# Transformer layer: block-sparse grouped attention, then norms and a LoRA-expert feed-forward

A Trainium2 kernel in raw Bass, and a series of changes to it. Each change is traced through the code, then its result is given.

The kernel runs three phases, `project`, `attend` and `finish`, each with one instruction stream per engine and ordering by explicit semaphores, many of which start with a `CREDIT`. `project` normalises and transposes token groups, multiplies by `wqk` and `wv`, applies the rotary table and stores split queries and keys and the values. `attend` walks units of 512 queries: PE issues `scores` one step ahead of `context`, ACT takes the exponentials, and between them PE places chunks of maximum work for later units into six slots per step, as computed by `interleave`. DVE reduces each chunk from one of two `ps_max` banks; when a unit's chunks are done, PE turns its negated maxima into a row (`turn_row`), ACT moves it and SP puts it in place for that unit's `scores`. `finish` does the dense layer, the norms, the router and the feed-forward per tile.

## The inputs

The reference program's inputs, by name, type and shape:

~~~text
L0_attn_hidden_states: float32 [2, 2048, 1024]
L0_attn_w_qkv: float32 [1536, 1024]
L0_attn_b_qkv: float32 [1536]
L0_attn_w_dense: float32 [1024, 1024]
L0_attn_b_dense: float32 [1024]
L0_ffn_W_base: float32 [1024, 1024]
L0_ffn_b_base: float32 [1024]
L0_ffn_W_router: float32 [8, 1024]
L0_ffn_A: float32 [8, 16, 1024]
L0_ffn_B: float32 [8, 1024, 16]
~~~

## The kernel

This version passes the check below. Parts that the changes do not touch are left out, as marked.

~~~python
from contextlib import ExitStack
import numpy as np
import concourse.bass as bass
from concourse import mybir
F32 = mybir.dt.float32
F32R = mybir.dt.float32r
BF16 = mybir.dt.bfloat16
ALU = mybir.AluOpType
ACT = mybir.ActivationFunctionType
AX = mybir.AxisListType
P = 128
BATCH, SEQ, HID = 2, 2048, 1024
HEADS, GROUPS = 32, 8
HD = HID // HEADS
QPG = HEADS // GROUPS
EXPERTS, RANK = 8, 16
ER = EXPERTS * RANK
KC = HID // P
TG = 512
NTG = BATCH * SEQ // TG
TPG = TG // P
UPB = SEQ // TG
QK_TILES = GROUPS + GROUPS * HD // P
BLOCK, LOCAL, VERT = 64, 16, 8
BPT = P // BLOCK
LT = LOCAL // BPT
EPS = 1e-5
SM_SCALE = 1.0 / HD
NEG = -1.0e30
CREDIT = 16
def max_segments(tile):
    end = (tile + 1) * P
    if tile < LT:
        start, pieces = 0, []
        while end - start > 0:
            width = (end - start) % 512 or 512
            pieces.append((start, width))
            start += width
        return pieces
    start = (tile - LT) * P + BLOCK
    return [(start, BLOCK)] + [(start + BLOCK + i * 512, 512) for i in range(2)]
def has_vertical(tile):
    return tile > (VERT - 1) // BPT + LT
def edge_is_vertical(tile):
    return (BPT * (tile - LT) + 2) % VERT == 0
def steps_of(unit):
    first = unit * TPG
    last = first + TPG - 1
    steps = []
    for key in range(0, last + 1):
        lo = max(key, first)
        full = min(key + LT - 1, last)
        start = (lo - first) * P
        mid = max(full - first + 1, 0) * P if full >= lo else start
        end = mid
        if first <= key + LT <= last:
            end = mid + (P if edge_is_vertical(key + LT) else BLOCK)
        if (BPT * key + 2) % VERT == 0 and has_vertical(last) and key + LT < last:
            end = TG
        if end > start:
            steps.append((key, start, mid, end))
    steps.sort(key=lambda s: (s[0] != first, s[0]))
    assert steps[0][1] == 0 and steps[0][2] == TG
    return steps
def bank_width(tile, seg):
    width = max_segments(tile)[seg][1]
    return width + BLOCK if seg == 0 and has_vertical(tile) else width
SLOTS = 6
def interleave(steps, chunks):
    LEAD, FIXED_STEP, FIXED_CHUNK = 0.44, 250, 60
    places, now = [], 0
    for u in range(UPB):
        for s, (_, start, _, end) in enumerate(steps[u]):
            span = end - start + FIXED_STEP
            places += [(now + span * slot / SLOTS, u, s, slot) for slot in range(SLOTS)]
            now += span
    cost = [bank_width(u * TPG + tl, seg) + FIXED_CHUNK for u in range(UPB) for tl, _, seg in chunks[u]]
    order = [(u, c) for u in range(UPB) for c in range(len(chunks[u]))]
    slots = [[[[] for _ in range(SLOTS)] for _ in steps[u]] for u in range(UPB)]
    rows = [{} for _ in range(UPB)]
    first, spent = [], 0
    waiting = []
    def place(time):
        wrap = time < 0
        time += now if wrap else 0
        index = next(i for i, p in enumerate(places) if p[0] >= time or i == len(places) - 1)
        return wrap, places[index][1:]
    for (u, c), width in zip(order, cost):
        time = (spent / sum(cost) - LEAD) * now
        spent += width
        wrap, (pu, ps, slot) = place(time)
        slots[pu][ps][slot].append((u + (UPB if wrap else 0), c))
        if c == len(chunks[u]) - 1:
            waiting.append((time + now / 60, u))
        if wrap:
            first.append(("chunk", u, c))
    both = [(time - now, u, s, slot, True) for time, u, s, slot in places] + [(*p, False) for p in places]
    for time, unit in waiting:
        _, u, s, _, wrap = next(p for p in both if p[0] >= time and p[3] == 0 and p[2] + 1 < len(steps[p[1]]))
        assert s not in rows[u]
        rows[u][s] = unit + (UPB if wrap else 0)
    base = [sum(len(c) for c in chunks[:u]) for u in range(UPB)]
    base += [base[u] + sum(len(c) for c in chunks) for u in range(UPB)]
    for u in range(UPB):
        for s in rows[u]:
            later = [x for pu in range(u, UPB) for ps in range(s if pu == u else 0, len(steps[pu]))
                     for sl in slots[pu][ps] for x in sl]
            later = later or [(x[0] + UPB, x[1]) for x in slots[0][0][0]]
            unit, c = later[0]
            rows[u][s] = (rows[u][s], base[unit] + c)
    turned = sorted((r[0] - UPB, r[1] - base[UPB]) for row in rows for r in row.values() if r[0] >= UPB)
    for unit, count in reversed(turned):
        at = [i for i, e in enumerate(first) if e[0] == "chunk" and base[e[1]] + e[2] == count]
        first.insert(at[0] if at else len(first), ("row", unit, count))
    return slots, rows, first
def project(nc, x, w_qk, b_qk, w_v, b_v, rope, ident, q_hi, q_lo, k_hi, k_lo, v_out):
    with ExitStack() as ctx:
        sb = lambda name, shape, dt=F32: ctx.enter_context(nc.sbuf_tensor(name, shape, dt))
        ps = lambda name: ctx.enter_context(nc.psum_tensor(name, [P, 512], F32))
        sem = lambda name: ctx.enter_context(nc.semaphore(name))
        wqk = sb("wqk", [P, KC, QK_TILES * P])
        wv = sb("wv", [P, KC, GROUPS * HD])
        bqk = sb("bqk", [P, QK_TILES])
        bv = sb("bv", [P, GROUPS * HD])
        idn = sb("idn_p", [P, P])
        xin = sb("xin", [P, TPG, HID])
        stats = sb("stats_p", [P, TPG, 2, 6])
# ... lines 128 to 131 left out
        xn = [sb(f"xn{i}", [P, HID]) for i in range(2)]
        x_t = [sb(f"x_t{i}", [P, KC, TG]) for i in range(2)]
        cos_sin = [sb(f"cos_sin{i}", [P, 2, TG]) for i in range(2)]
        raw = [sb(f"raw{i}", [P, TG]) for i in range(2)]
        swapped = [sb(f"swapped{i}", [P, TG]) for i in range(2)]
        with_cos = [sb(f"with_cos{i}", [P, TG]) for i in range(2)]
        with_sin = [sb(f"with_sin{i}", [P, TG]) for i in range(2)]
        turned = [sb(f"turned{i}", [P, TG]) for i in range(2)]
        hi = [sb(f"hi{i}", [P, TG], F32R) for i in range(2)]
        lo = [sb(f"lo{i}", [P, TG], F32R) for i in range(2)]
        v_sb = [sb(f"v_sb{i}", [P, GROUPS * HD]) for i in range(2)]
        ps_t = [ps(f"ps_t{i}") for i in range(2)]
        ps_qk = [ps(f"ps_qk{i}") for i in range(4)]
        ps_v = [ps(f"ps_v{i}") for i in range(2)]
        passed = sem("passed_p")
        weights_in = sem("weights_in")
        consts_in = sem("consts_in")
        wv_in = sem("wv_in")
        x_in = [sem(f"x_in{t}") for t in range(TPG)]
        rope_in = [sem(f"rope_in{i}") for i in range(2)]
        stats_done = sem("stats_done")
        aggr_done = sem("aggr_done")
        eps_done = sem("eps_done")
        rstd_done = sem("rstd_done")
        xn_done = sem("xn_done")
        tr_done = sem("tr_done")
        xt_done = sem("xt_done")
        qk_done = sem("qk_done")
        raw_done = sem("raw_done")
        swap_done = sem("swap_done")
        cos_done = sem("cos_done")
        sin_done = sem("sin_done")
        turned_done = sem("turned_done")
        hi_done = sem("hi_done")
        lo_done = sem("lo_done")
        vps_done = sem("vps_done")
        v_done = sem("v_done")
        qk_stored = [sem(f"qk_stored{i}") for i in range(2)]
        v_stored = [sem(f"v_stored{i}") for i in range(2)]
        def x_tile(n, t):
            return x[bass.ds((n * TPG + t) * P, P), :]
        def table_loads(n, j):
            return (n - j) * 8 + 16
        NORM_AT = [1, 3, 5, 7]
        MOVE_AT = [2, 4, 6, 8]
        LAST = NTG - 1
        def loop_groups(eng, body):
            with eng.Fori(0, NTG // 2 - 1) as i:
                for j in range(2):
                    body(i * 2 + j, j, False)
            for j in range(2):
                body(NTG - 2 + j, j, j == 1)
        block = ctx.enter_context(nc.Block())
        @block.sync
        def _(sp):
            for i in range(2):
                sp.sem_inc(qk_stored[i], CREDIT * 4)
                sp.sem_inc(v_stored[i], CREDIT)
            sp.dma_start(idn[:], ident).then_inc(consts_in, 16)
            for t in range(TPG):
                sp.dma_start(xin[:, t, :], x_tile(0, t)).then_inc(x_in[t], 16)
            sp.dma_start(bqk[:], b_qk).then_inc(consts_in, 16)
            sp.dma_start(bv[:], b_v.partition_broadcast(P)).then_inc(consts_in, 16)
            for k in range(KC):
                sp.dma_start(wqk[:, k, :], w_qk[k * P:(k + 1) * P, :]).then_inc(weights_in, 16)
            sp.dma_start(cos_sin[0][:], rope[0]).then_inc(rope_in[0], 16)
            sp.dma_start(wv[:], w_v.rearrange("(k p) n -> p k n", p=P)).then_inc(wv_in, 16)
            for t in range(TPG):
                sp.wait_ge(xn_done, t + 1)
                sp.dma_start(xin[:, t, :], x_tile(1, t)).then_inc(x_in[t], 16)
            def body(n, j, last):
                if not last:
                    sp.dma_start(cos_sin[1 - j][:], rope[bass.ds(n + 1, 1)].rearrange("o p a s -> (o p) a s")
                                 ).then_inc(rope_in[1 - j], 16)
                for r in range(QK_TILES):
                    m = n * QK_TILES + r
                    sp.wait_ge(lo_done, m + 1 + CREDIT)
                    for part, (dq, dk) in ((hi, (q_hi, k_hi)), (lo, (q_lo, k_lo))):
                        if r < GROUPS:
                            dst = dq[bass.ds(n * GROUPS + r, 1)].rearrange("o p s -> (o p) s")
                        else:
                            dst = dk[bass.ds(n * 2 + (r - GROUPS), 1)].rearrange("o p s -> (o p) s")
                        sp.dma_start(dst.bitcast(F32), part[r % 2][:].bitcast(F32)
                                     ).then_inc(qk_stored[r % 2], 16)
                    if r in MOVE_AT and not last and not (isinstance(n, int) and n + 2 > LAST):
                        t = MOVE_AT.index(r)
                        sp.wait_ge(xn_done, (n + 1) * TPG + t + 1)
                        sp.dma_start(xin[:, t, :], x_tile(n + 2, t)).then_inc(x_in[t], 16)
                for t in range(TPG):
                    sp.wait_ge(v_done, n * TPG + t + 1 + CREDIT)
                    sp.dma_start(v_out[bass.ds((n * TPG + t) * P, P), :], v_sb[t % 2][:]
                                 ).then_inc(v_stored[t % 2], 16)
            loop_groups(sp, body)
            for i in range(2):
                sp.wait_ge(qk_stored[i], CREDIT * 4 + NTG * QK_TILES * 16)
                sp.wait_ge(v_stored[i], CREDIT + NTG * TPG // 2 * 16)
        @block.gpsimd
        def _(pool):
            pool.sem_inc(sin_done, CREDIT)
            pool.memset(minus_half[:], -0.5).then_inc(rstd_done, 1)
            def group_rstd(n):
                pool.wait_ge(eps_done, n + 1)
                if isinstance(n, int) and n == 0:
                    pool.wait_ge(rstd_done, 1)
                pool.tensor_tensor(rstd[:], var_eps[:], minus_half[:], ALU.pow).then_inc(rstd_done, 1)
            group_rstd(0)
            def body(n, j, last):
                pool.wait_ge(rope_in[j], table_loads(n, j))
                if not last:
                    group_rstd(n + 1)
                for r in range(QK_TILES):
                    m = n * QK_TILES + r
                    pool.wait_ge(swap_done, m + 1)
                    pool.wait_ge(turned_done, m - 1 + CREDIT)
                    pool.tensor_tensor(with_sin[r % 2][:], swapped[r % 2][:], cos_sin[j][:, 1, :],
                                       ALU.mult).then_inc(sin_done, 1)
            loop_groups(pool, body)
        @block.scalar
        def _(act):
            act.sem_inc(raw_done, CREDIT)
            act.sem_inc(xt_done, CREDIT)
            def move(n, t, buf):
                for half in range(2):
                    act.wait_ge(tr_done, (n * TPG + t) * 2 + half + 1)
                    act.activation(x_t[buf][:, half * 4:half * 4 + 4, t * P:(t + 1) * P],
                                   ps_t[half][:].rearrange("p (k s) -> p k s", k=4),
                                   ACT.Copy).then_inc(xt_done, 1)
            act.wait_ge(consts_in, 48)
            for t in range(TPG):
                move(0, t, 0)
            def body(n, j, last):
                def split_hi(r):
                    m = n * QK_TILES + r
                    act.wait_ge(turned_done, m + 1 + CREDIT)
                    act.wait_ge(qk_stored[r % 2], (n * (QK_TILES // 2) + r // 2) * 32 + CREDIT * 4)
                    act.activation(hi[r % 2][:], turned[r % 2][:], ACT.Copy,
                                   scale=SM_SCALE if r < GROUPS else 1.0).then_inc(hi_done, 1)
                for r in range(QK_TILES + 2):
                    if r < QK_TILES:
                        m = n * QK_TILES + r
                        act.wait_ge(qk_done, m + 1)
                        act.wait_ge(cos_done, m - 1 + CREDIT)
                        act.activation(raw[r % 2][:], ps_qk[(j * QK_TILES + r) % 4][:], ACT.Identity,
                                       bias=bqk[:, r:r + 1]).then_inc(raw_done, 1)
                    if r >= 2:
                        split_hi(r - 2)
                    if r in MOVE_AT and not last:
                        move(n + 1, MOVE_AT.index(r), 1 - j)
            loop_groups(act, body)
        @block.vector
        def _(dve):
# ... lines 283 to 310 left out
            def body(n, j, last):
                dve.wait_ge(rope_in[j], table_loads(n, j))
                if not last:
                    group_stats(n + 1)
                for r in range(QK_TILES + 3):
                    if r < QK_TILES:
                        m = n * QK_TILES + r
                        dve.wait_ge(raw_done, m + 1 + CREDIT)
                        dve.wait_ge(sin_done, m - 1 + CREDIT)
                        dve.sem_inc(passed, 1)
                        dve.stream_shuffle(swapped[r % 2][:], raw[r % 2][:],
                                           [(i + HD // 2) % HD for i in range(HD)]).then_inc(swap_done, 1)
                        dve.wait_ge(turned_done, m - 1 + CREDIT)
                        dve.tensor_tensor(with_cos[r % 2][:], raw[r % 2][:], cos_sin[j][:, 0, :],
                                          ALU.mult).then_inc(cos_done, 1)
                    if r >= 3:
                        q = r - 3
                        dve.wait_ge(hi_done, n * QK_TILES + q + 1)
                        dve.scalar_tensor_tensor(lo[q % 2][:], turned[q % 2][:],
                                                 SM_SCALE if q < GROUPS else 1.0,
                                                 hi[q % 2][:].bitcast(F32), op0=ALU.mult,
                                                 op1=ALU.subtract).then_inc(lo_done, 1)
                    if 1 <= r <= QK_TILES:
                        m = n * QK_TILES + r - 1
                        dve.wait_ge(cos_done, m + 1 + CREDIT)
                        dve.wait_ge(sin_done, m + 1 + CREDIT)
                        dve.wait_ge(lo_done, m - 1 + CREDIT)
                        dve.tensor_tensor(turned[(r - 1) % 2][:], with_cos[(r - 1) % 2][:],
                                          with_sin[(r - 1) % 2][:], ALU.add).then_inc(turned_done, 1)
                    if r in NORM_AT and not last:
                        normalise(n + 1, NORM_AT.index(r))
                for t in range(TPG):
                    dve.wait_ge(vps_done, n * TPG + t + 1)
                    dve.wait_ge(v_stored[t % 2], (n * 2 + t // 2) * 16 + CREDIT)
                    dve.tensor_tensor(v_sb[t % 2][:], ps_v[t % 2][:, 0:GROUPS * HD], bv[:],
                                      ALU.add).then_inc(v_done, 1)
            loop_groups(dve, body)
        @block.tensor
        def _(pe):
            def transposes(n, t):
                pe.wait_ge(xn_done, n * TPG + t + 1)
                for half in range(2):
                    pe.wait_ge(xt_done, (n * TPG + t - 1) * 2 + half + 1 + CREDIT)
                    for c in range(4):
                        k = half * 4 + c
                        last = pe.transpose(ps_t[half][:, c * P:(c + 1) * P],
                                            xn[t % 2][:, k * P:(k + 1) * P], idn[:])
                    last.then_inc(tr_done, 1)
            pe.wait_ge(consts_in, 48)
            for t in range(TPG):
                transposes(0, t)
            pe.wait_ge(weights_in, KC * 16)
            pe.wait_ge(wv_in, 16)
            def body(n, j, last):
                pe.wait_ge(xt_done, (n + 1) * TPG * 2 + CREDIT)
                for r in range(QK_TILES):
                    m = n * QK_TILES + r
                    pe.wait_ge(raw_done, m - 3 + CREDIT)
                    for k in range(KC):
                        mm = pe.matmul(ps_qk[(j * QK_TILES + r) % 4][:], wqk[:, k, r * P:(r + 1) * P],
                                       x_t[j][:, k, :], start=(k == 0), stop=(k == KC - 1))
                    mm.then_inc(qk_done, 1)
                    if r in MOVE_AT and not last:
                        transposes(n + 1, MOVE_AT.index(r))
                for t in range(TPG):
                    pe.wait_ge(v_done, n * TPG + t - 1 + CREDIT)
                    for k in range(KC):
                        mm = pe.matmul(ps_v[t % 2][:, 0:GROUPS * HD], x_t[j][:, k, t * P:(t + 1) * P],
                                       wv[:, k, :], start=(k == 0), stop=(k == KC - 1))
                    mm.then_inc(vps_done, 1)
            loop_groups(pe, body)
def attend(nc, masks, ident, q_hi, q_lo, k_hi, k_lo, v_in, o_out, sum_out, finish_weights):
    STEPS = [steps_of(u) for u in range(UPB)]
    NS = [len(s) for s in STEPS]
    CHUNKS = [[(tl, h, c) for h in range(QPG) for tl in range(TPG)
               for c in range(len(max_segments(u * TPG + tl)))] for u in range(UPB)]
    NCH = [len(c) for c in CHUNKS]
    UNITS = 2 * UPB
    step0 = [sum(NS[w % UPB] for w in range(u)) for u in range(UNITS + 1)]
    chunk0 = [sum(NCH[w % UPB] for w in range(u)) for u in range(UNITS + 1)]
    fixes = [[s for s in STEPS[u] if s[0] >= u * TPG or s[3] > s[2]] for u in range(UPB)]
    fix0 = [sum(len(fixes[w % UPB]) * QPG for w in range(u)) for u in range(UNITS + 1)]
    BODY_STEPS, BODY_CHUNKS, BODY_FIXES = step0[-1], chunk0[-1], fix0[-1]
    assert BODY_STEPS % 2 == 0 and all(n % 2 == 0 for n in NCH)
    BODIES = BATCH * GROUPS // 2
    with ExitStack() as ctx:
        sb = lambda name, shape, dt=F32: ctx.enter_context(nc.sbuf_tensor(name, shape, dt))
        ps = lambda name: ctx.enter_context(nc.psum_tensor(name, [P, 512], F32))
        sem = lambda name: ctx.enter_context(nc.semaphore(name))
# ... lines 400 to 406 left out
        o_sb = [sb(f"o_sb{i}", [P, 2, TG]) for i in range(2)]
        idn = sb("idn_a", [P, P])
        idn_bf = sb("idn_bf", [P, P], BF16)
        mask_f = sb("mask_f", [P, P + BLOCK])
        mask_bf = sb("mask_bf", [P, P + BLOCK], BF16)
        ps_max = [ps(f"ps_max{i}") for i in range(2)]
        ps_s = [ps(f"ps_s{h}") for h in range(QPG)]
        ps_o = [ps(f"ps_o{i}") for i in range(2)]
        passed = sem("passed_a")
        consts_in = sem("consts_in_a")
# ... lines 417 to 472 left out
        def _(sp):
            for i in range(2):
                sp.sem_inc(row_in[i], CREDIT)
                sp.sem_inc(o_stored[i], CREDIT)
            sp.dma_start(idn[:], ident).then_inc(consts_in, 16)
            sp.dma_start(mask_f[:], masks).then_inc(consts_in, 16)
            def put_row(u, n):
# ... lines 480 to 498 left out
            def body(n, last):
                for u in range(UNITS):
                    if not (last and u + 3 >= UNITS):
                        sp.wait_ge(scores_done, (n * BODY_STEPS + step0[u]) * QPG + CREDIT)
                        load_q(sp, n + (u + 3) // UNITS, (u + 3) % UNITS)
                    if u == UPB and not last:
                        sp.wait_ge(pv_done, (n * BODY_STEPS + step0[UPB]) * 2 + CREDIT)
                        load_kv(sp, n + 1, 0)
                    if u > 0:
                        store_o(n, u - 1)
                    for unit, _ in rows_in(u, last).values():
                        put_row(unit, n)
                store_o(n, UNITS - 1)
                if not last:
                    load_kv(sp, n + 1, 1)
# ... lines 514 to 517 left out
        def _(pool):
            for j in range(2):
                pool.memset(v1[j][:, :, HD:2 * HD], 1.0).then_inc(ones_set, 1)
            def body(n, last):
                for u in range(UNITS):
                    for s, (key, start, mid, end) in enumerate(STEPS[u % UPB]):
                        step = step0[u] + s
                        if (key, start, mid, end) not in fixes[u % UPB]:
                            continue
                        for h in range(QPG):
                            pool.wait_ge(exp_done, (n * BODY_STEPS + step) * QPG + h + 1)
                            pool.sem_inc(passed, 1)
                            p = probs[step % 2][h]
                            if key >= (u % UPB) * TPG:
                                pool.affine_select(out=p[:, start:start + P], in_=p[:, start:start + P],
                                                   compare_op=ALU.is_ge, fill=0.0, base=0,
                                                   pattern=[[1, P]], channel_multiplier=-1
                                                   ).then_inc(fix_done, 1)
                            else:
                                pool.affine_select(out=p[:, mid:end], in_=p[:, mid:end],
                                                   compare_op=ALU.is_ge, fill=0.0, base=-BLOCK,
                                                   pattern=[[0, end - mid]], channel_multiplier=1
                                                   ).then_inc(fix_done, 1)
            loop_bodies(pool, body)
        @block.scalar
        def _(act):
            act.sem_inc(row_done, CREDIT)
            act.sem_inc(o_done, CREDIT)
            for dst, src in finish_weights:
                act.dma_start(dst, src).then_inc(weights3_in, 16)
            def row(u, n, bank):
                act.wait_ge(rowt_done, n * UNITS + u + 1)
                act.wait_ge(row_in[u % 2], (n * (UNITS // 2) + u // 2) * 16 + CREDIT)
# ... lines 551 to 560 left out
            def body(n, last):
                for u in range(UNITS):
                    turned = rows_in(u, last)
                    for s, (key, start, mid, end) in enumerate(STEPS[u % UPB]):
                        step = step0[u] + s
                        for h in range(QPG):
                            if h % 2 == 0:
                                act.wait_ge(pv_done, (n * BODY_STEPS + step - 2) * 2 + h // 2 + 1 + CREDIT)
                            act.wait_ge(scores_done, (n * BODY_STEPS + step) * QPG + h + 1 + CREDIT)
                            act.activation(probs[step % 2][h][:, start:end], ps_s[h][:, start:end],
                                           ACT.Exp).then_inc(exp_done, 1)
                            if h == 0 and s - 1 in turned:
                                unit, count = turned[s - 1]
                                row(unit, n, count % 2)
                            if s == 0 and u > 0 and h % 2:
                                out(u - 1, n, h // 2)
                out(UNITS - 1, n, 0)
                out(UNITS - 1, n, 1)
            loop_bodies(act, body)
            act.wait_ge(weights3_in, 16 * len(finish_weights))
        @block.vector
        def _(dve):
            dve.sem_inc(reduced, CREDIT)
            dve.sem_inc(neg_done, CREDIT)
            dve.wait_ge(consts_in, 32)
            dve.tensor_copy(idn_bf[:], idn[:]).then_inc(consts_bf, 1)
            dve.tensor_copy(mask_bf[:], mask_f[:]).then_inc(consts_bf, 1)
            for j in range(2):
                dve.memset(kp[j][3 * HD:3 * HD + 1, :].bitcast(F32), 1.0).then_inc(ones_set, 1)
            def maxima(u, n, c):
# ... lines 591 to 598 left out
                if c == NCH[u % UPB] - 1:
# ... lines 600 to 602 left out
                    dve.tensor_reduce(neg_max[u % 2][:], part_max[:, :, 0:n_seg], AX.X, ALU.max,
                                      negate=True).then_inc(neg_done, 1)
            for what, unit, c in first:
                if what == "chunk":
                    maxima(unit, 0, c)
            def body(n, last):
                for u in range(UNITS):
                    for unit, c in chunks_in(u, last):
                        maxima(unit, n, c)
            loop_bodies(dve, body)
        @block.tensor
        def _(pe):
            pe.sem_inc(scores_done, CREDIT)
            pe.sem_inc(pv_done, CREDIT)
            def chunk(u, c, n, row_unit):
# ... lines 618 to 646 left out
                if diag:
                    mm = pe.matmul(bank[:, width - P:width], idn_bf[:], mask_bf[:, 0:P],
                                   start=False, stop=True)
                mm.then_inc(chunk_done, 1)
            def turn_row(u, n, count, last):
                pe.wait_ge(neg_done, n * UNITS + u + 1 + CREDIT)
                pe.wait_ge(reduced, n * BODY_CHUNKS + (min(count, BODY_CHUNKS + 1) if last else count)
                           - 1 + CREDIT)
                pe.transpose(ps_max[count % 2][0:QPG * TPG, 0:P], neg_max[u % 2][:], idn[:]
# ... lines 656 to 666 left out
            def context(u, s, h, n):
# ... lines 668 to 681 left out
                if h % 2:
                    mm.then_inc(pv_done, 1)
            pe.wait_ge(consts_bf, 2)
            pe.wait_ge(ones_set, 4)
# ... lines 686 to 696 left out
            def body(n, last):
                row_unit = row_before
                for u in range(UNITS):
                    turned = rows_in(u, last)
                    for s in range(NS[u % UPB]):
                        for half in range(2):
                            for h in (half * 2, half * 2 + 1):
                                if s + 1 < NS[u % UPB]:
                                    scores(u, s + 1, h, n)
                                elif not (last and u + 1 == UNITS):
                                    scores(u + 1, 0, h, n)
                                if h == 0 and s in turned:
                                    row_unit = turned[s][0]
                                    turn_row(row_unit, n, turned[s][1], last)
                                row_unit = chunks(u, slots[u % UPB][s][half * 3 + h % 2], n, last, row_unit)
                            context(u, s, half * 2, n)
                            context(u, s, half * 2 + 1, n)
                            row_unit = chunks(u, slots[u % UPB][s][half * 3 + 2], n, last, row_unit)
                assert last or row_unit == row_before
# ... lines 716 to 723 left out
def finish(nc, weights, x, b_dense, b_base, rev_index, ident, o_in, sum_in, inv_dram, out):
    w_dense, w_base, w_ra, b_lora = weights
    with ExitStack() as ctx:
        sb = lambda name, shape, dt=F32: ctx.enter_context(nc.sbuf_tensor(name, shape, dt))
        ps = lambda name, width=512: ctx.enter_context(nc.psum_tensor(name, [P, width], F32))
        sem = lambda name: ctx.enter_context(nc.semaphore(name))
# ... lines 730 to 783 left out
        NT = NTG * TPG
        def loop_tiles(eng, body):
            with eng.Fori(0, NTG - 1) as n:
                for t in range(TPG):
                    body(n, t, NT)
            for t in range(TPG):
                body(NTG - 1, t, TPG - 1 - t)
        block = ctx.enter_context(nc.Block())
        @block.sync
        def _(sp):
            sp.dma_start(inv[0][:].rearrange("p k s -> p (k s)"),
                         sum_in.rearrange("b h s -> (b h s)").rearrange("(p n) -> p n", p=P)
                         ).then_inc(sums_in, 16)
            sp.dma_start(idn[:], ident).then_inc(consts_in, 16)
            sp.dma_start(bd[:], b_dense.partition_broadcast(P)).then_inc(consts_in, 16)
            sp.dma_start(bb[:], b_base.partition_broadcast(P)).then_inc(consts_in, 16)
# ... lines 800 to 816 left out
            load(0, 1)
            def body(n, t, rest):
                if rest >= 2:
                    sp.wait_ge(dense_done, n * TPG + t + 1)
                    sp.wait_ge(x1_done, n * TPG + t + 1)
                    load(n, t + 2)
                sp.wait_ge(out_done, n * TPG + t + 1 + CREDIT)
                sp.dma_start(out[bass.ds((n * TPG + t) * P, P), :], out_sb[t % 2][:]
                             ).then_inc(out_stored[t % 2], 16)
# ... lines 826 to 829 left out
        def _(pool):
            for i in range(2):
                pool.sem_inc(out_stored[i], CREDIT * 2)
            pool.memset(minus_half[:], -0.5).then_inc(half_set, 1)
            pool.wait_ge(half_set, 1)
            def root(k, n, t):
                n, i = n + t // TPG, t % 2
                pool.wait_ge(eps_done[k], n * TPG + t % TPG + 1)
                pool.tensor_tensor(rstd[k][i][:], var_eps[k][i][:], minus_half[:], ALU.pow
                                   ).then_inc(rstd_done[k], 1)
            root(0, 0, 0)
            root(1, 0, 0)
            def body(n, t, rest):
                if rest >= 1:
                    root(0, n, t + 1)
                    root(1, n, t + 1)
                root(2, n, t)
                pool.wait_ge(z_done, n * TPG + t + 1 + CREDIT)
                pool.wait_ge(out_stored[t % 2], (n * 2 + t // 2) * 16 + CREDIT * 2)
                pool.tensor_tensor(out_sb[t % 2][:], z_sb[t % 2][:], x1[t % 2][:], ALU.add
                                   ).then_inc(out_done, 1)
            loop_tiles(pool, body)
        @block.scalar
        def _(act):
            act.sem_inc(x2_moved, CREDIT)
            act.sem_inc(hwt_done, CREDIT)
            def affine(k, src, dst, n, t, done):
                n, i = n + t // TPG, t % 2
                act.wait_ge(shift_done[k], n * TPG + t % TPG + 1)
                act.activation(dst[i][:], src[i][:], ACT.Identity, bias=shift[k][i][:],
                               scale=rstd[k][i][:]).then_inc(done, 1)
            affine(0, a_sb, y_sb, 0, 0, y_done)
            def body(n, t, rest):
                i = t % 2
                for half_ in range(2):
                    act.wait_ge(x2_turned, (n * TPG + t) * 2 + half_ + 1)
                    act.activation(x2_t[i][:, half_ * 4:half_ * 4 + 4, :],
                                   ps_x[half_][:].rearrange("p (k s) -> p k s", k=4), ACT.Copy
                                   ).then_inc(x2_moved, 1)
                act.wait_ge(gap_done, n * TPG + t + 1)
                act.activation(expo[i][:], gap[i][:], ACT.Exp).then_inc(expo_done, 1)
                act.wait_ge(hwt_turned, n * TPG + t + 1)
                act.activation(hw_t[i][:], ps_h[:, 0:P], ACT.Copy).then_inc(hwt_done, 1)
                if rest >= 1:
                    affine(0, a_sb, y_sb, n, t + 1, y_done)
                act.wait_ge(out_done, n * TPG + t - 1 + CREDIT)
                affine(2, f_sb, z_sb, n, t, z_done)
            loop_tiles(act, body)
        @block.vector
        def _(dve):
# ... lines 880 to 883 left out
            def link(ins, n):
                ins.then_inc(chain if n is not None else chain_first, 1)
                count[0] += 1
                if n is None:
# ... lines 888 to 901 left out
            def divide(n, t):
# ... lines 903 to 905 left out
                dve.wait_ge(inv_loaded[i], (n * 2 + t // 2 + 1) * 64)
                dve.tensor_tensor(ctx_t[i][:], ctx_t[i][:], inv[i][:], ALU.mult).then_inc(ctx_done, 1)
            def evacuate_dense(n, t):
                n, t = n + t // TPG, t % TPG
                dve.wait_ge(dense_done, n * TPG + t + 1)
                dve.tensor_tensor(a_sb[t % 2][:], ps_d[:], bd[:], ALU.add).then_inc(a_done, 1)
            def attention_norms(n, t, links):
                n, t = n + t // TPG, t % TPG
                i, tile = t % 2, n * TPG + t
                dve.wait_ge(a_done, tile + 1 + CREDIT)
                norm_stats(0, a_sb[i], i, links)
                norm_shift(0, i, tile)
# ... lines 918 to 926 left out
            def router(n, t):
# ... lines 928 to 948 left out
                link(dve.scalar_tensor_tensor(comb[i][:], second[i][:], w2[i][:], comb[i][:],
                                              op0=ALU.mult, op1=ALU.add), n)
                dve.tensor_tensor(hw[i][:].rearrange("p (e r) -> p e r", r=RANK),
                                  ps_ra[:, EXPERTS:EXPERTS + ER].rearrange("p (e r) -> p e r", r=RANK),
                                  comb[i][:].unsqueeze(2).to_broadcast([P, EXPERTS, RANK]),
                                  ALU.mult).then_inc(hw_done, 1)
            def ffn_norm(n, t):
                i, tile = t % 2, n * TPG + t
# ... lines 957 to 962 left out
            LINKS_PER_BODY = TPG * (3 * 2 + 14)
# ... lines 964 to 970 left out
            attention_norms(0, 0, None)
            def body(n, t, rest):
                if t == 0:
                    count[0] = 0
                router(n, t)
                if rest >= 1:
                    evacuate_dense(n, t + 1)
                if rest >= 2:
                    divide(n, t + 2)
                if rest >= 1:
                    attention_norms(n, t + 1, n)
                ffn_norm(n, t)
                assert t < TPG - 1 or rest == 0 or count[0] == LINKS_PER_BODY, count
            loop_tiles(dve, body)
        @block.tensor
        def _(pe):
            def dense(n, t):
                n, t = n + t // TPG, t % TPG
                i, tile = t % 2, n * TPG + t
                pe.wait_ge(ctx_done, tile + 1)
                pe.wait_ge(a_done, tile + CREDIT)
                for half_ in range(2):
                    for k in range(KC):
                        mm = pe.matmul(ps_d[:, half_ * 512:(half_ + 1) * 512], ctx_t[i][:, k, :],
                                       w_dense[:, k, half_ * 512:(half_ + 1) * 512],
                                       start=(k == 0), stop=(k == KC - 1))
                mm.then_inc(dense_done, 1)
            pe.wait_ge(consts_in, 64)
            dense(0, 0)
            def body(n, t, rest):
                i, tile = t % 2, n * TPG + t
                if rest >= 1:
                    dense(n, t + 1)
                pe.wait_ge(xn2_done, tile + 1)
                for half_ in range(2):
                    pe.wait_ge(x2_moved, (tile - 1) * 2 + half_ + 1 + CREDIT)
                    for c in range(4):
                        k = half_ * 4 + c
                        mm = pe.transpose(ps_x[half_][:, c * P:(c + 1) * P],
                                          xn2[i][:, k * P:(k + 1) * P], idn[:])
                    mm.then_inc(x2_turned, 1)
                pe.wait_ge(x2_moved, tile * 2 + 2 + CREDIT)
                for k in range(KC):
                    mm = pe.matmul(ps_ra[:, 0:EXPERTS + ER], x2_t[i][:, k, :], w_ra[:, k, :],
                                   start=(k == 0), stop=(k == KC - 1))
                mm.then_inc(ra_done, 1)
                pe.wait_ge(f_done, tile + CREDIT)
                for half_ in range(2):
                    for k in range(KC):
                        pe.matmul(ps_f[:, half_ * 512:(half_ + 1) * 512], x2_t[i][:, k, :],
                                  w_base[:, k, half_ * 512:(half_ + 1) * 512],
                                  start=(k == 0), stop=False)
                pe.wait_ge(hw_done, tile + 1)
                pe.transpose(ps_h[:, 0:P], hw[i][:], idn[:]).then_inc(hwt_turned, 1)
                pe.wait_ge(hwt_done, tile + 1 + CREDIT)
                for half_ in range(2):
                    mm = pe.matmul(ps_f[:, half_ * 512:(half_ + 1) * 512], hw_t[i][:],
                                   b_lora[:, half_ * 512:(half_ + 1) * 512], start=False, stop=True)
                mm.then_inc(ffn_done, 1)
            loop_tiles(pe, body)
def build(nc, x, w_qk, b_qk, w_v, b_v, w_dense, b_dense, w_base, b_base, w_ra, b_lora, rope, ident,
          masks, rev_index, out):
    kept = lambda name, shape, dt: nc.dram_tensor(name, shape, dt, kind="Internal").ap()
    q_hi, q_lo = (kept(f"q_{k}", [NTG * GROUPS, QPG * HD, TG], F32R) for k in ("hi", "lo"))
    k_hi, k_lo = (kept(f"k_{k}", [NTG * GROUPS, HD, TG], F32R) for k in ("hi", "lo"))
    v_all = kept("v_all", [BATCH * SEQ, GROUPS * HD], F32)
    o_all = kept("o_all", [NTG * GROUPS, QPG * HD, TG], F32)
    sums = kept("sums", [NTG * GROUPS, QPG, TG], F32)
    inv_sums = kept("inv_sums", [NTG * GROUPS, QPG, TG], F32)
    k_tiles = [k.rearrange("(a g) d s -> a (g d) s", g=P // HD) for k in (k_hi, k_lo)]
    project(nc, x, w_qk, b_qk, w_v, b_v, rope, ident, q_hi, q_lo, k_tiles[0], k_tiles[1], v_all)
    with ExitStack() as ctx:
        sb = lambda name, shape: ctx.enter_context(nc.sbuf_tensor(name, shape, F32))
        wd, wb = sb("wd", [P, KC, HID]), sb("wb", [P, KC, HID])
        wra, bl = sb("wra", [P, KC, EXPERTS + ER]), sb("bl", [P, HID])
        loads = []
        for dst, src in ((wd, w_dense), (wb, w_base), (wra, w_ra)):
            loads += [(dst[:, k, :], src[k * P:(k + 1) * P, :]) for k in range(KC)]
        loads.append((bl[:], b_lora))
        attend(nc, masks, ident, q_hi, q_lo, k_hi, k_lo, v_all, o_all, sums, loads)
        finish(nc, (wd, wb, wra, bl), x, b_dense, b_base, rev_index, ident, o_all, sums, inv_sums, out)
def rope_table():
# ... lines 1053 to 1058 left out
    table = np.stack([np.tile(cos.T, (P // HD, 1)), np.tile(sin.T, (P // HD, 1))], axis=1)
    table = table.reshape(P, 2, UPB, TG).transpose(2, 0, 1, 3)
    return np.ascontiguousarray(np.tile(table, (BATCH, 1, 1, 1)).astype(np.float32))
def kernel(L0_attn_hidden_states, L0_attn_w_qkv, L0_attn_b_qkv, L0_attn_w_dense, L0_attn_b_dense,
# ... lines 1063 to 1093 left out
    aps = [nc.dram_tensor(f"{k}_dram", v.shape, F32, kind="ExternalInput").ap() for k, v in given.items()]
    out = nc.dram_tensor("out_dram", [BATCH * SEQ, HID], F32, kind="ExternalOutput").ap()
# ... lines 1096 to 1099 left out
~~~

## The check

Each version is built for the chip and then run in the instruction-level simulator with its race detector on. The run must end, and the outputs must be finite and agree with the reference within bounds. A version can fail by a data race (a PSUM bank conflict among them), a semaphore race, a deadlock, NaN or inf, wrong values, a read of memory that it has not written, or a refusal by the build. The simulator fills memory that was never written with NaN and refuses most reads of bytes that still belong to an earlier tile.

## Change 1, to the kernel above

~~~diff
--- before.py
+++ after.py
@@ -67,7 +67,7 @@
     return width + BLOCK if seg == 0 and has_vertical(tile) else width
 SLOTS = 6
 def interleave(steps, chunks):
-    LEAD, FIXED_STEP, FIXED_CHUNK = 0.44, 250, 60
+    LEAD, MARGIN, FIXED_STEP, FIXED_CHUNK = 0.42, 0.008, 150, 130
     places, now = [], 0
     for u in range(UPB):
         for s, (_, start, _, end) in enumerate(steps[u]):
@@ -78,27 +78,24 @@
     order = [(u, c) for u in range(UPB) for c in range(len(chunks[u]))]
     slots = [[[[] for _ in range(SLOTS)] for _ in steps[u]] for u in range(UPB)]
     rows = [{} for _ in range(UPB)]
-    first, spent = [], 0
-    waiting = []
-    def place(time):
-        wrap = time < 0
-        time += now if wrap else 0
-        index = next(i for i, p in enumerate(places) if p[0] >= time or i == len(places) - 1)
-        return wrap, places[index][1:]
+    both = [(time - now, u, s, slot, True) for time, u, s, slot in places] + [(*p, False) for p in places]
+    first, spent, at = [], 0, -1
+    taken = []
     for (u, c), width in zip(order, cost):
         time = (spent / sum(cost) - LEAD) * now
         spent += width
-        wrap, (pu, ps, slot) = place(time)
+        at = next(i for i, p in enumerate(both) if i > at and p[0] >= time and i not in taken)
+        _, pu, ps, slot, wrap = both[at]
         slots[pu][ps][slot].append((u + (UPB if wrap else 0), c))
         if c == len(chunks[u]) - 1:
-            waiting.append((time + now / 60, u))
+            row = next(i for i, p in enumerate(both) if p[0] >= both[at][0] + MARGIN * now
+                       and p[3] == 0 and p[2] + 1 < len(steps[p[1]]))
+            taken += [row, row + 1]
+            _, pu, ps, _, row_wrap = both[row]
+            assert ps not in rows[pu]
+            rows[pu][ps] = u + (UPB if row_wrap else 0)
         if wrap:
             first.append(("chunk", u, c))
-    both = [(time - now, u, s, slot, True) for time, u, s, slot in places] + [(*p, False) for p in places]
-    for time, unit in waiting:
-        _, u, s, _, wrap = next(p for p in both if p[0] >= time and p[3] == 0 and p[2] + 1 < len(steps[p[1]]))
-        assert s not in rows[u]
-        rows[u][s] = unit + (UPB if wrap else 0)
     base = [sum(len(c) for c in chunks[:u]) for u in range(UPB)]
     base += [base[u] + sum(len(c) for c in chunks) for u in range(UPB)]
     for u in range(UPB):
~~~

`interleave` gets new constants, gives every chunk its own place in `both` in increasing order, and reserves two places for each unit's row, found `MARGIN` after the unit's last chunk. Two things are to be checked: whether `slots` still holds chunks in `order` where wrapped and unwrapped chunks meet, and whether each row's `count` in `rows` names the next chunk, so `turn_row` takes a free `ps_max` bank.

The 37 steps sum to `now` = 19502 and the 144 chunks cost 72992. `at` only grows, and the first 222 entries of `both` are the wrapped copies of the places. The first chunk, at time −8190.8, takes unit 2, step 9, slot 0. The last, at 11139.6, takes unit 2, step 8, slot 4. No slot receives both kinds, and unwrapped chunk 143 stands ahead of wrapped chunk 144. At the other meeting, index 222, flag and unit change together, so `order` is kept.

The rows of units 2, 3, 0 and 1 land at unit 1 step 5, unit 2 step 9, and unit 3 steps 2 and 10. All come before the steps whose PE code issues step 0 of those units.

`later[0]` is the first chunk from slot 0 of the row's step on, and PE calls `turn_row` at `h == 0`, ahead of slot 0. The counts are 99, 144, 165 and 195. The `reduced` wait asks for `count - 1` chunks, which includes chunk `count - 2`, the previous user of `ps_max[count % 2]`. The bank is free.

Verdict: it passes the check.

Result: the version passed the check.

## Change 2, on top of change 1

~~~diff
--- before.py
+++ after.py
@@ -67,7 +67,7 @@
     return width + BLOCK if seg == 0 and has_vertical(tile) else width
 SLOTS = 6
 def interleave(steps, chunks):
-    LEAD, MARGIN, FIXED_STEP, FIXED_CHUNK = 0.42, 0.008, 150, 130
+    LEAD, MARGIN, FIXED_STEP, FIXED_CHUNK = 0.44, 0.017, 150, 130
     places, now = [], 0
     for u in range(UPB):
         for s, (_, start, _, end) in enumerate(steps[u]):
~~~

In `interleave`, `LEAD` rises from 0.42 to 0.44 and `MARGIN` from 0.008 to 0.017, which moves chunks earlier and sets each row further behind its unit's last chunk. Two things are to be checked: whether every unit's row is still turned before `scores` first needs that unit, and whether `turn_row`'s `reduced` wait can be met in the last body when a row's `count` exceeds `BODY_CHUNKS`.

`now` is 19502, so `MARGIN` is 331.5. Unit 2's last chunk sits at 4197.0; 4528.5 just misses step 4 of unit 1 at 4528, so the row goes to step 5. Unit 3's last chunk at 10854.3 puts its row at unit 2, step 9. The rows of units 0 and 1 go to unit 3, steps 1 and 10. PE issues step 0 of the next unit in the last step: step 7 of unit 1, 11 of unit 2, 12 of unit 3, 3 of unit 0. Every row comes at least two steps earlier, and ACT's `row` one step after the turn follows scores that PE issued before the turn.

Four wrapped chunks fill slots 2 to 5 of unit 2's step 8, so unit 3's row has count 148. In the second half of a body that is 292, above `BODY_CHUNKS` = 288. In the last body `min(292, 289) - 1` makes the target 288, all chunks of that body, whose last is placed in step 8, slot 1. In other bodies the four extra chunks precede the turn, so 291 is reached.

Verdict: it passes the check.

Result: the version passed the check.

## Change 3, to the kernel above

~~~diff
--- before.py
+++ after.py
@@ -67,7 +67,7 @@
     return width + BLOCK if seg == 0 and has_vertical(tile) else width
 SLOTS = 6
 def interleave(steps, chunks):
-    LEAD, FIXED_STEP, FIXED_CHUNK = 0.44, 250, 60
+    LEAD, MARGIN, FIXED_STEP, FIXED_CHUNK = 0.42, 0.008, 150, 130
     places, now = [], 0
     for u in range(UPB):
         for s, (_, start, _, end) in enumerate(steps[u]):
~~~

In `interleave`, `LEAD` becomes 0.42, `FIXED_STEP` 150 and `FIXED_CHUNK` 130, and a constant `MARGIN` is defined that the rest of the function does not read. Two things are to be checked: whether every unit's row still falls after its last chunk and before `scores` first needs that unit, and whether each row's `count` still gives `turn_row` a `ps_max` bank that `reduced` shows free.

With 150 per step `now` is 19502, and with 130 per chunk the cost sum is 72992. A row goes to the first eligible step at the last chunk's time plus `now / 60` = 325. Unit 2: 4547.8 gives 4872.8, so unit 1, step 5 at 5190. Unit 3: 11139.6 gives 11464.7, so unit 2, step 10 at 11940, one step before PE issues unit 3's step 0 in step 11. Units 0 and 1 go to unit 3, steps 2 and 10. Each unit's last chunk lies in an earlier step than its row; unit 3's is in step 8, slot 4. For the tight case ACT's `row` follows its exponential of step 11, `h` = 0, whose scores PE issued in step 10 before `turn_row`.

The first wrapped chunk falls in step 9, slot 0, behind that last unwrapped one, so slot lists follow `order`. `later[0]` gives counts 99, 149, 165 and 195, and `reduced` at `count - 1` covers chunk `count - 2` of the same bank. In the last body 293 is cut to 289, which asks for all 288 chunks.

Verdict: it passes the check.

Result: the version passed the check.

## Change 4, on top of change 3

~~~diff
--- before.py
+++ after.py
@@ -67,7 +67,7 @@
     return width + BLOCK if seg == 0 and has_vertical(tile) else width
 SLOTS = 6
 def interleave(steps, chunks):
-    LEAD, MARGIN, FIXED_STEP, FIXED_CHUNK = 0.42, 0.008, 150, 130
+    LEAD, FIXED_STEP, FIXED_CHUNK = 0.38, 250, 60
     places, now = [], 0
     for u in range(UPB):
         for s, (_, start, _, end) in enumerate(steps[u]):
~~~

In `interleave`, `LEAD` becomes 0.38, `FIXED_STEP` 250 and `FIXED_CHUNK` 60, and the unread `MARGIN` is dropped, so chunks and rows are placed later relative to the steps. Two things are to be checked: whether the row of each unit, the last one included, is turned before PE issues `scores` for that unit's step 0, and whether each `count` in `rows` still matches PE's chunk order.

`now` is 23202 and the cost sum 62912. Unit 3's last chunk has 62340 spent before it, so its time is (0.9909 − 0.38)·23202 = 14174, and its row looks from 14561 on. Unit 2's step 10 starts at 14140, too early. Step 11 starts at 14646 but fails `p[2] + 1 < len(steps[p[1]])`, since 12 < 12 is false. The next place is unit 3, step 0, so unit 3's own row is stored in `rows[3][0]`.

PE issues `scores(u + 1, 0, h, n)` for unit 3 already in unit 2, step 11, and needs the row there; `row_in[1]` has had only unit 1's put. SP reaches `put_row` for unit 3 in its iteration `u` = 3, behind `store_o(n, 2)`. ACT calls `out` for unit 2 in unit 3, step 0, behind a `scores_done` target of 24·4 + 1 above `CREDIT`. PE has supplied 96 and stands before the next. `turn_row` itself lies further down the same PE stream.

The count, 149, does name the next chunk, but PE waits for SP, SP for ACT and ACT for PE.

Verdict: it deadlocks.

Result: the version deadlocked.

~~~text
DeadlockException: Deadlock detected!
simulate(): machine quiescent with 7 timeline(s) still parked — deadlock:
  Core 0: PE waits for SP, SP waits for ACT, ACT waits for PE.
  The program has branches, so an instruction said to be still to come may never run.
  Core 0: PE is stuck at I-19218 (FusedRegOps, just before kernel.py:664): row_in1 (Sem144) is 32 and must be >= 48. SP I-3159 (DMACopy, kernel.py:481) adds 16 on each pass of its loop, and SP is stuck in that loop at I-18935; 7 more instructions would add to it.
  Core 0: SP is stuck at I-18935 (FusedRegOps, just before kernel.py:489): o_done (Sem154) is 20 and must be >= 22. ACT I-5659 (Activation, kernel.py:557) adds 1 on each pass of its loop, and ACT is stuck in that loop at I-6237; 31 more instructions would add to it.
[cut]
~~~

## Change 5, on top of change 1

~~~diff
--- before.py
+++ after.py
@@ -356,8 +356,6 @@
             pe.wait_ge(consts_in, 48)
             for t in range(TPG):
                 transposes(0, t)
-            pe.wait_ge(weights_in, KC * 16)
-            pe.wait_ge(wv_in, 16)
             def body(n, j, last):
                 pe.wait_ge(xt_done, (n + 1) * TPG * 2 + CREDIT)
                 for r in range(QK_TILES):
~~~

In `project`, the tensor engine no longer waits on `weights_in` and `wv_in` between its first transposes and the main loop. Two things are to be checked: whether another wait orders the first `ps_qk` matmuls after all DMAs into `wqk`, and whether another wait orders the first `ps_v` matmuls after the DMA into `wv`.

SP issues eight DMAs into `wqk`, one per `k`, each adding 16 to `weights_in`. They follow the loads of `idn`, the first `xin` tiles, `bqk` and `bv`. Before the first `ps_qk` matmul PE waits for `consts_in` at 48, which are `idn`, `bqk` and `bv`; for `xn_done` in `transposes`; for `xt_done`, raised by ACT's `move`; and for `raw_done` at 0 − 3 + 16 = 13, which `act.sem_inc(raw_done, CREDIT)` already meets. No engine waits for `weights_in`. The first matmul therefore reads `wqk[:, 0, 0:128]` while the DMA that writes it may still be in flight.

`wv_in` has no waiter left either. The `x_tile(1, t)` loads are issued behind the load of `wv` on SP's queue, and PE waits for them through `xn_done` before the first `ps_v` matmul. The read of `wv` comes only after ten QK tiles, so the unordered read of `wqk` at `r` = 0, `k` = 0 is met first. On a chip the product could be formed from stale weights.

Verdict: it fails with a data race.

Result: the version failed with a data race.

~~~text
RaceCondition: Single-core race (core 0)
READ(wqk) without proper synchronization with prior op WRITE(wqk) that updates weights_in to 16, but this READ only waited on weights_in >= 0. The prior op is SDMA packets on HWDGE queue of SP (qSPDynamicHW) engines 0,1,2,3,4,5,6,7,8,9,10,11,12,13,14,15 (#7 on engine 0).
Prior Instruction I-63 :  SP DMACopy out=[dt.float32@wqk_set:[[10240, 128], [1, 1280]]] in=[dt.float32@w_qk_dram_set:[[1280, 128], [1, 1280]]] queue=qSPDynamicHW mode=Copy oob_is_err=True cce_op=AluOpType.bypass single_packet=False ant_dge_precooked=True  update:S[weights_in]+=16
[cut]
~~~
